# A change to a kernel

A Trainium2 kernel in Tile for eight cores. Each change is traced through the code before it is run; then its result is given, and at the end why.

## The inputs

From the reference program:

~~~python
kernel_name = 'mk_recurrent_d1_jaxref_r4_74a9dc'
~~~

The reference program's inputs, by name, type and shape, before any split over the cores:

~~~text
L0_attn_x: bfloat16 [8, 512, 256]
L0_attn_Wq: bfloat16 [256, 256]
L0_attn_bq: bfloat16 [256]
L0_attn_Wdown: bfloat16 [256, 64]
L0_attn_bdown: bfloat16 [64]
L0_attn_Wup: bfloat16 [64, 512]
L0_attn_bup: bfloat16 [512]
L0_attn_Wout: bfloat16 [256, 256]
L0_attn_bout: bfloat16 [256]
L0_ffn_W_qkv: bfloat16 [256, 768]
L0_ffn_b_qkv: bfloat16 [768]
L0_ffn_W_gate: bfloat16 [256, 8]
L0_ffn_b_gate: bfloat16 [8]
L0_ffn_W_experts: bfloat16 [8, 256, 256]
L0_ffn_b_experts: bfloat16 [8, 256]
~~~

## The kernel

This version passes the check below.

~~~python
import ml_dtypes
import numpy as np
import concourse.bass as bass
import concourse.tile as tile
from concourse import mybir
from concourse.libnrt import (
    PhysicalAddress,
    get_dma_mask_from_physical,
    logical_to_physical_core_id,
)
_N_CORES = 8
F32 = mybir.dt.float32
BF16 = mybir.dt.bfloat16
ACTF = mybir.ActivationFunctionType
ALU = mybir.AluOpType
AX = mybir.AxisListType
ENG = mybir.EngineType
T, D, H, HD, E, DL = 512, 256, 16, 16, 8, 64
NT = T // 128
NG = 4
def input_shard_spec():
    return {"L0_attn_x": (("core_a", "core_b", "hbm"), None, None)}
def _view(t, off, dims):
    b = t[:] if not isinstance(t, bass.AP) else t
    return bass.AP(b.tensor, b.offset + off, [b.ap[0], *[list(d) for d in dims]])
def _route(arm):
    base = arm.logical - arm.logical % 8
    phys = lambda r: logical_to_physical_core_id(base + r, arm.node_id_4, trn_type="TRN2")
    dst = phys(0)
    masks = [get_dma_mask_from_physical(phys(r), dst) for r in range(8)]
    return arm.logical % 8, masks, PhysicalAddress.from_phys(dst, node_id=arm.node_id_4)
def kernel(tc: tile.TileContext, ins: dict, outs: list) -> None:
    nc = tc.nc
    ins = {k: v[tuple(slice(None) for _ in v.shape)] for k, v in ins.items()}
    x_in = ins["L0_attn_x"][0]
    out = outs[0][:, :, :]
    ident_d = nc.inline_tensor(np.eye(128, dtype=np.float32).astype(ml_dtypes.bfloat16), name="ident_c")
    ind_d = nc.inline_tensor(np.repeat(np.eye(8, dtype=np.float32), 16, axis=0).astype(ml_dtypes.bfloat16), name="ind_c")
    with (
        tc.tile_pool(name="const", bufs=1) as cp,
        tc.tile_pool(name="work", bufs=2) as wp,
        tc.tile_pool(name="pp", bufs=4) as pp,
        tc.tile_pool(name="dram", bufs=1, space=bass.MemoryType.DRAM) as dp,
    ):
        recv = cp.tile([128, 8, NT, D], BF16, name="recv")
        with tc.collective(
            replica_groups=[list(range(8))], shared_outs=[recv[:]], sems=NT
        ) as cc:
            with tc.manual_schedule(engines={ENG.PE, ENG.SP}):
                _body(tc, nc, ins, x_in, out, ident_d, ind_d, cp, wp, pp, dp, recv, cc)
def _body(tc, nc, ins, x_in, out, ident_d, ind_d, cp, wp, pp, dp, recv, cc):
    pa = tc.tile_pool(name="pa", bufs=8, space=bass.MemoryType.PSUM)
    mp = pa.__enter__()
    x_sb = cp.tile([128, NT, D], BF16, name="x_sb")
    xv = x_in.rearrange("(t p) d -> p t d", p=128)
    nc.sync.dma_start(out=x_sb[:, 0:2, :], in_=xv[:, 0:2, :])
    nc.scalar.dma_start(out=x_sb[:, 2:4, :], in_=xv[:, 2:4, :])
    ident = cp.tile([128, 128], BF16, name="ident")
    nc.sync.dma_start(out=ident[:], in_=ident_d[:, :])
    wqkv = cp.tile([128, 2, 3 * D], BF16, name="wqkv")
    wqv = ins["L0_ffn_W_qkv"].rearrange("(k p) c -> p k c", p=128)
    nc.sync.dma_start(out=wqkv[:, 0, :], in_=wqv[:, 0, :])
    nc.scalar.dma_start(out=wqkv[:, 1, :], in_=wqv[:, 1, :])
    bqkv = cp.tile([1, 3 * D], BF16, name="bqkv")
    nc.scalar.dma_start(out=bqkv[:], in_=ins["L0_ffn_b_qkv"].unsqueeze(0))
    wg = cp.tile([128, 2, E], BF16, name="wg")
    nc.sync.dma_start(out=wg[:], in_=ins["L0_ffn_W_gate"].rearrange("(k p) c -> p k c", p=128))
    bg = cp.tile([128, E], BF16, name="bg")
    nc.sync.dma_start(out=bg[:], in_=ins["L0_ffn_b_gate"].unsqueeze(0).broadcast_to([128, E]))
    wdn = cp.tile([128, 2, DL], BF16, name="wdn")
    nc.sync.dma_start(out=wdn[:], in_=ins["L0_attn_Wdown"].rearrange("(k p) c -> p k c", p=128))
    bdn = cp.tile([1, DL], BF16, name="bdn")
    nc.sync.dma_start(out=bdn[:], in_=ins["L0_attn_bdown"].unsqueeze(0))
    wup = cp.tile([128, 2 * D], BF16, name="wup")
    nc.gpsimd.memset(wup[:], 0.0)
    nc.sync.dma_start(out=wup[0:DL, :], in_=ins["L0_attn_Wup"][:, :])
    nc.sync.dma_start(out=wup[DL:DL + 1, :], in_=ins["L0_attn_bup"].unsqueeze(0))
    wq = cp.tile([128, 2, D], BF16, name="wq")
    nc.sync.dma_start(out=wq[:], in_=ins["L0_attn_Wq"].rearrange("(k p) c -> p k c", p=128))
    bqb = cp.tile([128, D], BF16, name="bqb")
    nc.sync.dma_start(out=bqb[:], in_=ins["L0_attn_bq"].unsqueeze(0).broadcast_to([128, D]))
    we = cp.tile([128, 2, E, D], BF16, name="we")
    for k in range(2):
        nc.sync.dma_start(
            out=we[:, k, :, :],
            in_=ins["L0_ffn_W_experts"][:, k * 128:(k + 1) * 128, :].rearrange("e p f -> p e f"),
        )
    be = cp.tile([128, D], BF16, name="be")
    nc.gpsimd.memset(be[:], 0.0)
    nc.sync.dma_start(out=be[0:E, :], in_=ins["L0_ffn_b_experts"][:, :])
    nc.sync.dma_start(out=be[32:33, :], in_=ins["L0_ffn_b_qkv"][2 * D:3 * D].unsqueeze(0))
    wo = cp.tile([128, 2, D], BF16, name="wo")
    nc.sync.dma_start(out=wo[:], in_=ins["L0_attn_Wout"].rearrange("(k p) c -> p k c", p=128))
    bo = cp.tile([128, D], BF16, name="bo")
    nc.sync.dma_start(out=bo[:], in_=ins["L0_attn_bout"].unsqueeze(0).broadcast_to([128, D]))
    ones = cp.tile([1, 1], BF16, name="ones")
    nc.vector.memset(ones[:], 1.0)
    eps = cp.tile([128, 1], F32, name="eps")
    nc.vector.memset(eps[:], 1e-5)
    kbd = [cp.tile([128, T // 16, 128], BF16, name=f"kbd{i}") for i in range(2)]
    vbd = [cp.tile([128, T // 16, 128], BF16, name=f"vbd{i}") for i in range(2)]
    warm = cp.tile([128, 512], BF16, name="warm")
    nc.vector.memset(warm[:], 0.0)
    nc.vector.memset(kbd[0][:], 0.0)
    ind = cp.tile([128, 8], BF16, name="ind")
    nc.gpsimd.dma_start(out=ind[:], in_=ind_d[:, :])
    latT = cp.tile([128, T], BF16, name="latT")
    nc.gpsimd.memset(latT[DL:128, :], 0.0)
    nc.gpsimd.memset(latT[DL:DL + 1, :], 1.0)
    vF = cp.tile([128, NT, H, HD + 1], BF16, name="vF")
    nc.gpsimd.memset(vF[:, :, :, HD:HD + 1], 1.0)
    cT = cp.tile([128, T], BF16, name="cT")
    nc.gpsimd.memset(cT[:], 0.0)
    nc.gpsimd.memset(cT[32:33, :], 1.0)
    io = cp.tile([128, E], F32, name="io")
    for e in range(E):
        nc.gpsimd.memset(io[:, e:e + 1], float(e))
    for z in (vbd[0], kbd[1], vbd[1]):
        nc.gpsimd.memset(z[:], 0.0)
    wps = mp.tile([128, 512], F32, name="wps", tag="b")
    for _ in range(13):
        nc.tensor.matmul(wps[:], lhsT=warm[:, 0:128], rhs=warm[:], start=True, stop=True)
    st = cp.tile([128, NT, 6], F32, name="st")
    mv = cp.tile([128, NT, 2], F32, name="mv")
    sd = cp.tile([128, NT], F32, name="sd")
    rstd = cp.tile([128, NT], F32, name="rstd")
    xn = cp.tile([128, NT, D], BF16, name="xn")
    xnT = cp.tile([128, 2, T], BF16, name="xnT")
    nc.scalar.activation(out=sd[:, 0:1], in_=eps[:], func=ACTF.Sqrt)
    for hf in range(2):
        h2 = slice(2 * hf, 2 * hf + 2)
        for t in (2 * hf, 2 * hf + 1):
            nc.vector.bn_stats(out=st[:, t, :], in_=x_sb[:, t, :])
            nc.vector.bn_aggr(out=mv[:, t, :], in_=st[:, t, :])
        nc.scalar.activation(out=sd[:, h2], in_=mv[:, h2, 1], func=ACTF.Sqrt, bias=eps[:, 0:1])
    edum = cp.tile([128, 1], F32, name="edum")
    nc.scalar.activation(out=edum[:], in_=sd[:, 3:4], func=ACTF.Exp, scale=0.0)
    def ln(hf):
        h2 = slice(2 * hf, 2 * hf + 2)
        nc.vector.reciprocal(out=rstd[:, h2], in_=sd[:, h2])
        pt = mp.tile([128, 2, 512], BF16, name="pt", tag="b")
        for t in (2 * hf, 2 * hf + 1):
            nc.vector.tensor_scalar(
                out=xn[:, t, :], in0=x_sb[:, t, :], scalar1=mv[:, t, 0:1], scalar2=rstd[:, t:t + 1],
                op0=ALU.subtract, op1=ALU.mult,
            )
            for k in range(2):
                nc.tensor.transpose(
                    out=pt[:, k, (t % 2) * 128:(t % 2 + 1) * 128], in_=xn[:, t, k * 128:(k + 1) * 128],
                    identity=ident[:]
                )
        nc.vector.tensor_copy(out=xnT[:, :, hf * 256:hf * 256 + 256], in_=pt[:, :, 0:256])
    def head(g, j):
        o, b = divmod(g, 2)
        return 8 * b + 2 * j + o
    bF = cp.tile([128, 4], F32, name="bF")
    bd = cp.tile([DL, 1], F32, name="bd")
    def biases():
        pbq = mp.tile([128, 512], F32, name="pbq", tag="b")
        for b in range(2):
            for i in range(2):
                nc.tensor.matmul(pbq[:, 2 * b + i:2 * b + i + 1],
                                 lhsT=bqkv[0:1, i * D + 128 * b:i * D + 128 * b + 128], rhs=ones[0:1, 0:1],
                                 start=True, stop=True)
        nc.tensor.matmul(pbq[0:DL, 8:9], lhsT=bdn[0:1, :], rhs=ones[0:1, 0:1], start=True, stop=True)
        nc.vector.tensor_copy(out=bF[:], in_=pbq[:, 0:4])
        nc.vector.tensor_copy(out=bd[:], in_=pbq[0:DL, 8:9])
    qkF = [cp.tile([128, 2, T], BF16, name=f"qkF{g}") for g in range(NG)]
    def projF(b, lo, hi):
        cs = slice(lo, hi)
        for i in range(2):
            ps = mp.tile([128, 512], F32, name="ps", tag="b")
            for k in range(2):
                nc.tensor.matmul(ps[:, 0:hi - lo], lhsT=wqkv[:, k, i * D + 128 * b:i * D + 128 * b + 128],
                                 rhs=xnT[:, k, cs], start=(k == 0), stop=(k == 1))
            bias = bF[:, 2 * b + i:2 * b + i + 1]
            if i == 1:
                nc.scalar.activation(out=qkF[b][:, i, cs], in_=ps[:, 0:hi - lo], func=ACTF.Identity, bias=bias)
            else:
                nc.vector.tensor_scalar(out=qkF[b][:, i, cs], in0=ps[:, 0:hi - lo], scalar1=bias, scalar2=None,
                                        op0=ALU.add)
        if hi == T:
            nc.sync.dma_start(out=qkF[2 + b][0:112, :, :], in_=qkF[b][16:128, :, :])
    def projVF(t2):
        ps = mp.tile([128, 512], F32, name="ps", tag="b")
        for t in (2 * t2, 2 * t2 + 1):
            for k in range(2):
                nc.tensor.matmul(
                    ps[:, (t % 2) * D:(t % 2 + 1) * D], lhsT=xnT[:, k, t * 128:(t + 1) * 128],
                    rhs=wqkv[:, k, 2 * D:3 * D], start=(k == 0), stop=(k == 1),
                )
        nc.vector.tensor_copy(
            out=vF[:, 2 * t2:2 * t2 + 2, :, 0:HD], in_=ps[:].rearrange("p (t h d) -> p t h d", t=2, h=H)
        )
    moe_sb = cp.tile([128, NT, D], F32, name="moe_sb")
    s_sb = cp.tile([128, NT, D], F32, name="s_sb")
    acc = {}
    def scores(us, sc):
        for kt in range(NT):
            for i, (c, g, j) in enumerate(us):
                r = slice(32 * j, 32 * j + 16)
                nc.tensor.matmul(
                    sc[:, i, kt * 128:(kt + 1) * 128], lhsT=qkF[g][r, 1, kt * 128:(kt + 1) * 128],
                    rhs=qkF[g][r, 0, c * 128:(c + 1) * 128], start=True, stop=True,
                )
    def pvmul(us, p):
        for i, (c, g, j) in enumerate(us):
            if c not in acc:
                acc[c] = [accp.tile([128, H, HD + 1], F32, name="accF", tag="acc"), 0]
            a = acc[c][0]
            h = head(g, j)
            for kt in range(NT):
                nc.tensor.matmul(a[:, h, :], lhsT=p[:, i, kt * 128:(kt + 1) * 128], rhs=vF[:, kt, h, :],
                                 start=(kt == 0), stop=(kt == NT - 1))
            acc[c][1] += 1
            if acc[c][1] == H:
                fin1(c)
    zt = {}
    def fin1(c):
        a = acc[c][0]
        rec = wp.tile([128, H], F32, name="recF")
        nc.vector.reciprocal(out=rec[:], in_=a[:, :, HD])
        z = cp.tile([128, D], F32, name=f"z{c}")
        nc.vector.tensor_tensor(out=z[:].rearrange("p (h d) -> p h d", h=H), in0=a[:, :, 0:HD],
                                in1=rec[:].unsqueeze(2).broadcast_to([128, H, HD]), op=ALU.mult)
        zt[c] = z
    def fin2(c):
        z = zt[c]
        nc.vector.tensor_tensor(out=z[:], in0=z[:], in1=moe_sb[:, c, :], op=ALU.add)
        th = wp.tile([128, D], F32, name="th")
        nc.scalar.activation(out=th[:], in_=z[:], func=ACTF.Tanh, scale=0.5)
        u = wp.tile([128, D], F32, name="u")
        nc.vector.tensor_tensor(out=u[:], in0=z[:], in1=s_sb[:, c, :], op=ALU.mult)
        w = wp.tile([128, D], F32, name="w")
        nc.vector.scalar_tensor_tensor(out=w[:], in0=th[:], scalar=1.0, in1=u[:], op0=ALU.add, op1=ALU.mult)
        y = cp.tile([128, D], BF16, name=f"y{c}")
        nc.vector.tensor_tensor(out=y[:], in0=w[:], in1=x_sb[:, c, :], op=ALU.add)
        send(c, y)
    def send(c, y):
        for arm in tc.SwitchCoreId([ENG.Pool]):
            rank, masks, dst = _route(arm)
            cc.remote_dma(
                recv[:, rank, c, :], y[:], remote_sem=cc.sems[c], pid=dst.pnc, routing_id=dst.rid,
                dma_engine_mask=masks[rank],
            )
    def store(c):
        ov = out.rearrange("r (c p) d -> c p r d", p=128)
        for arm in tc.SwitchCoreId([ENG.Pool, ENG.SP]):
            rank, masks, dst = _route(arm)
            if rank == 0:
                cc.wait_inc(cc.sems[c], sum(m.bit_count() for m in masks), acquire=[recv[:, :, c, :]])
                nc.sync.dma_start(out=ov[c], in_=recv[:, :, c, :])
    NB = T // 8
    bo2 = cp.tile([128, D], F32, name="bo2")
    nc.gpsimd.tensor_scalar(out=bo2[:], in0=bo[:], scalar1=0.5, scalar2=None, op0=ALU.mult)
    qd = cp.tile([128, NT, HD, H], BF16, name="qd")
    kd = cp.tile([128, NT, HD, H], BF16, name="kd")
    vn = cp.tile([128, NT, H, HD], BF16, name="vn")
    qD = dp.tile([T, D], BF16, name="qD")
    kD = dp.tile([T, D], BF16, name="kD")
    vD = dp.tile([T, D], BF16, name="vD")
    oD = dp.tile([T, D], BF16, name="oD")
    dD = dp.tile([T, H], F32, name="dD")
    qx = [cp.tile([128, NB // 2, H], BF16, name=f"qx{i}") for i in range(2)]
    def lat(hf):
        cs = slice(hf * 256, hf * 256 + 256)
        pl = mp.tile([128, 512], F32, name="pl", tag="b")
        for k in range(2):
            nc.tensor.matmul(pl[0:DL, 0:256], lhsT=wdn[:, k, :], rhs=xnT[:, k, cs], start=(k == 0), stop=(k == 1))
        nc.vector.tensor_scalar(out=latT[0:DL, cs], in0=pl[0:DL, 0:256], scalar1=bd[:, 0:1], scalar2=None, op0=ALU.add)
    def L_proj(t):
        ts_ = slice(t * 128, (t + 1) * 128)
        pk = mp.tile([128, 512], F32, name="pk", tag="b")
        nc.tensor.matmul(pk[:], lhsT=latT[:, ts_], rhs=wup[:], start=True, stop=True)
        pkv = pk[:].rearrange("p (g d) -> p g d", g=H)
        nc.scalar.copy(out=kd[:, t, :, :], in_=pkv[:, :, 0:16].rearrange("p g d -> p d g"))
        nc.scalar.copy(out=vn[:, t, :, :], in_=pkv[:, :, 16:32])
        pq = mp.tile([128, 512], F32, name="pq", tag="b")
        for k in range(2):
            nc.tensor.matmul(pq[:, 0:D], lhsT=xnT[:, k, ts_], rhs=wq[:, k, :], start=(k == 0), stop=(k == 1))
        nc.vector.tensor_tensor(
            out=qd[:, t, :, :], in0=pq[:, 0:D].rearrange("p (h d) -> p d h", h=H),
            in1=bqb[:].rearrange("p (h d) -> p d h", h=H), op=ALU.add,
        )
    def L_shuffle(hf):
        rows, tt = slice(hf * 256, hf * 256 + 256), slice(2 * hf, 2 * hf + 2)
        n = slice(hf * (NB // 2), (hf + 1) * (NB // 2))
        for sb, dr in ((kd, kD), (qd, qD), (vn, vD)):
            nc.sync.dma_start(out=dr[rows, :].rearrange("(t p) c -> p t c", p=128),
                              in_=sb[:, tt, :, :].rearrange("p t a b -> p t (a b)"))
        for eng, dr, bd_ in ((nc.sync, kD, kbd), (nc.gpsimd, vD, vbd)):
            src = dr[rows, :].rearrange("(n t) (d g) -> t d n g", t=8, d=16)
            for t8 in range(8):
                eng.dma_start(out=bd_[hf][16 * t8:16 * t8 + 16, :, 16 * t8:16 * t8 + 16], in_=src[t8])
            if dr is kD:
                nc.sync.dma_start(out=qx[hf][:], in_=qD[rows, :].rearrange("(n t) (d h) -> (t d) n h", t=8, d=16))
    et, dn = {}, {}
    def L_scores(hf):
        ps = mp.tile([128, NB // 2, H], F32, name="psS", tag="b")
        for n in range(NB // 2):
            nc.tensor.matmul(ps[:, n, :], lhsT=kbd[hf][:, n, :], rhs=qx[hf][:, n, :], start=True, stop=True)
        et[hf] = wp.tile([128, NB // 2, H], BF16, name="et")
        nc.scalar.activation(out=et[hf][:], in_=ps[:], func=ACTF.Exp, scale=0.25)
    def L_den(hf):
        rows = slice(hf * 256, hf * 256 + 256)
        pd = mp.tile([128, NB // 2, H], F32, name="psD", tag="b")
        nc.tensor.matmul(pd[0:8].rearrange("p n h -> p (n h)"), lhsT=ind[:], rhs=et[hf][:].rearrange("p n h -> p (n h)"),
                         start=True, stop=True)
        dS = wp.tile([8, NB // 2, H], F32, name="dS")
        nc.vector.tensor_copy(out=dS[:], in_=pd[0:8])
        nc.sync.dma_start(out=dD[rows, :].rearrange("(n t) h -> t n h", t=8), in_=dS[:])
    def L_pv(hf):
        rows = slice(hf * 256, hf * 256 + 256)
        po = mp.tile([128, NB // 2, H], F32, name="psO", tag="b")
        for n in range(NB // 2):
            nc.tensor.matmul(po[:, n, :], lhsT=vbd[hf][:, n, :], rhs=et[hf][:, n, :], start=True, stop=True)
        oS = wp.tile([128, NB // 2, H], BF16, name="oS")
        nc.vector.tensor_copy(out=oS[:], in_=po[:])
        nc.sync.dma_start(out=oD[rows, :].rearrange("(n t) (d h) -> (t d) n h", t=8, d=16), in_=oS[:])
        dt_ = wp.tile([128, 2, H], F32, name="dt")
        nc.sync.dma_start(out=dt_[:], in_=dD[rows, :].rearrange("(t p) h -> p t h", p=128))
        ot = wp.tile([128, 2, HD, H], BF16, name="ot")
        nc.sync.dma_start(out=ot[:].rearrange("p t d h -> p t (d h)"), in_=oD[rows, :].rearrange("(t p) c -> p t c", p=128))
        dn[hf] = [dt_, ot]
    def L_tr(hf):
        dt_, ot = dn[hf]
        rc = wp.tile([128, 2, H], F32, name="rcL")
        nc.vector.reciprocal(out=rc[:], in_=dt_[:])
        o = wp.tile([128, 2, H, HD], BF16, name="oL")
        po = mp.tile([128, 2, 2, 256], BF16, name="po", tag="b")
        for i in range(2):
            nc.vector.tensor_tensor(out=o[:, i, :, :].rearrange("p h d -> p d h"), in0=ot[:, i, :, :],
                                    in1=rc[:, i, :].unsqueeze(1).broadcast_to([128, HD, H]), op=ALU.mult)
            for k in range(2):
                nc.tensor.transpose(out=po[:, i, k, 0:128], in_=_view(o, i * D + k * 128, [[1, 128]]), identity=ident[:])
        oT = wp.tile([128, 2, 2, 128], BF16, name="oT")
        nc.vector.tensor_copy(out=oT[:], in_=po[:, :, :, 0:128])
        dn[hf] = oT
    def L_out(hf):
        oT = dn[hf]
        pso = mp.tile([128, 2, D], F32, name="pso", tag="b")
        for i in range(2):
            for k in range(2):
                nc.tensor.matmul(pso[:, i, :], lhsT=oT[:, i, k, :], rhs=wo[:, k, :], start=(k == 0), stop=(k == 1))
        nc.vector.scalar_tensor_tensor(
            out=s_sb[:, 2 * hf:2 * hf + 2, :], in0=pso[:], scalar=0.5,
            in1=bo2[:].unsqueeze(1).broadcast_to([128, 2, D]), op0=ALU.mult, op1=ALU.add,
        )
    def gating1():
        pg = mp.tile([128, 512], F32, name="pg", tag="b")
        for t in range(NT):
            for k in range(2):
                nc.tensor.matmul(pg[:, t * E:(t + 1) * E], lhsT=xnT[:, k, t * 128:(t + 1) * 128],
                                 rhs=wg[:, k, :], start=(k == 0), stop=(k == 1))
        lg = cp.tile([128, NT, E], F32, name="lg")
        nc.vector.tensor_tensor(
            out=lg[:], in0=pg[:, 0:NT * E].rearrange("p (t e) -> p t e", t=NT),
            in1=bg[:].unsqueeze(1).broadcast_to([128, NT, E]), op=ALU.add,
        )
        m8 = cp.tile([128, NT, E], F32, name="m8")
        i8 = cp.tile([128, NT, E], mybir.dt.uint32, name="i8")
        for t in range(NT):
            nc.vector.max(out=m8[:, t, :], in_=lg[:, t, :])
            nc.vector.max_index(out=i8[:, t, :], in_max=m8[:, t, :], in_values=lg[:, t, :])
        idx = cp.tile([128, NT, 2], F32, name="idx")
        nc.vector.tensor_copy(out=idx[:], in_=i8[:, :, 0:2])
        dl = cp.tile([128, NT, E], F32, name="dl")
        nc.vector.tensor_tensor(out=dl[:], in0=lg[:], in1=m8[:, :, 0:1].broadcast_to([128, NT, E]), op=ALU.subtract)
        eg = cp.tile([128, NT, E], F32, name="eg")
        nc.scalar.activation(out=eg[:], in_=dl[:], func=ACTF.Exp)
        sg = cp.tile([128, NT], F32, name="sg")
        nc.vector.tensor_reduce(out=sg[:], in_=eg[:], axis=AX.X, op=ALU.add)
        rg = cp.tile([128, NT], F32, name="rg")
        nc.vector.reciprocal(out=rg[:], in_=sg[:])
        mk = cp.tile([128, NT, 2, E], F32, name="mk")
        iob = io[:].unsqueeze(1).broadcast_to([128, NT, E])
        for i in range(2):
            nc.vector.tensor_tensor(out=mk[:, :, i, :], in0=iob, in1=idx[:, :, i:i + 1].broadcast_to([128, NT, E]),
                                    op=ALU.is_equal)
        nc.gpsimd.tensor_tensor(out=mk[:, :, 0, :], in0=mk[:, :, 0, :], in1=mk[:, :, 1, :], op=ALU.add)
        nc.gpsimd.tensor_tensor(out=eg[:], in0=eg[:], in1=rg[:].unsqueeze(2).broadcast_to([128, NT, E]), op=ALU.mult)
        cb = cp.tile([128, NT, E], BF16, name="cb")
        nc.gpsimd.tensor_tensor(out=cb[:], in0=eg[:], in1=mk[:, :, 0, :], op=ALU.mult)
        return cb
    def gating2(cb):
        pc = mp.tile([128, 1024], BF16, name="pc", tag="b")
        for t in range(NT):
            nc.tensor.transpose(out=pc[0:E, t * 128:(t + 1) * 128], in_=cb[:, t, :], identity=ident[:])
        nc.vector.tensor_copy(out=cT[0:E, :], in_=pc[0:E, 0:T])
        cd = dp.tile([E, T], BF16, name="cd")
        nc.sync.dma_start(out=cd[:], in_=cT[0:E, :])
        cbc = cp.tile([128, E, T], BF16, name="cbc")
        nc.sync.dma_start(out=cbc[:], in_=cd[:].unsqueeze(0).broadcast_to([128, E, T]))
        return cT, cbc
    st_moe = {}
    def moe_xs(e0):
        cT, cbc = st_moe["c"]
        if e0 == 0:
            st_moe["xs"] = cp.tile([128, E, 2, T], BF16, name="xs")
        xs = st_moe["xs"]
        for e in (e0, e0 + 1):
            nc.vector.tensor_tensor(
                out=xs[:, e, :, :], in0=xnT[:], in1=cbc[:, e, :].unsqueeze(1).broadcast_to([128, 2, T]), op=ALU.mult
            )
    def moe_mm(t, part):
        cT, xs = st_moe["c"][0], st_moe["xs"]
        ts_ = slice(t * 128, (t + 1) * 128)
        if part == 0:
            st_moe[t] = mp.tile([128, 512], F32, name="pm", tag="b")
            nc.tensor.matmul(st_moe[t][:, 0:D], lhsT=cT[:, ts_], rhs=be[:], start=True, stop=False)
        pm = st_moe[t]
        for e in range(4 * part, 4 * part + 4):
            for k in range(2):
                nc.tensor.matmul(pm[:, 0:D], lhsT=xs[:, e, k, ts_], rhs=we[:, k, e, :],
                                 start=False, stop=(e == E - 1 and k == 1))
        if part == 1:
            nc.vector.tensor_copy(out=moe_sb[:, t, :], in_=pm[:, 0:D])
    for _ in range(1):
        ln(0)
        ln(1)
        biases()
        projF(0, 0, 256)
        lat(0)
        projF(0, 256, T)
        cb = gating1()
        L_proj(0)
        lat(1)
        L_proj(1)
        L_shuffle(0)
        projF(1, 0, T)
        projVF(0)
        st_moe["c"] = gating2(cb)
        L_proj(2)
        L_proj(3)
        L_shuffle(1)
        projVF(1)
    pa.__exit__(None, None, None)
    with (
        tc.tile_pool(name="sc", bufs=2, space=bass.MemoryType.PSUM, reuse_waits="tile") as scp,
        tc.tile_pool(name="acc", bufs=1, space=bass.MemoryType.PSUM, reuse_waits="tile") as accp,
        tc.tile_pool(name="misc", bufs=1, space=bass.MemoryType.PSUM, reuse_waits="tile") as mp,
    ):
        units = [(c, g, j) for c in range(NT) for g in range(NG) for j in range(4)]
        groups = [units[0:2]] + [units[i:i + 3] for i in range(2, 62, 3)] + [units[62:64]]
        bg = {}
        def at(i, *fns):
            bg.setdefault(i, []).extend(fns)
        for i in range(4):
            at(i, lambda i=i: moe_xs(2 * i))
        at(3, lambda: L_scores(0))
        at(4, lambda: L_den(0))
        at(5, lambda: L_pv(0))
        at(6, lambda: moe_mm(0, 0))
        at(7, lambda: moe_mm(0, 1))
        at(8, lambda: L_scores(1))
        at(9, lambda: L_den(1))
        at(10, lambda: L_pv(1))
        at(11, lambda: moe_mm(1, 0))
        at(12, lambda: moe_mm(1, 1))
        at(13, lambda: L_tr(0))
        at(14, lambda: L_out(0), lambda: fin2(0), lambda: fin2(1), lambda: store(0), lambda: store(1))
        at(15, lambda: moe_mm(2, 0))
        at(16, lambda: moe_mm(2, 1))
        at(17, lambda: L_tr(1))
        at(18, lambda: L_out(1))
        at(19, lambda: moe_mm(3, 0), lambda: fin2(2), lambda: store(2))
        at(20, lambda: moe_mm(3, 1))
        n = len(groups)
        sct, pt = {}, {}
        def sc_(i):
            sct[i] = scp.tile([128, 3, T], F32, name="scores", tag="sc")
            scores(groups[i], sct[i])
        sc_(0)
        for i in range(n):
            m = len(groups[i])
            pt[i] = pp.tile([128, 3, T], BF16, name="p")
            nc.scalar.activation(out=pt[i][:, 0:m, :], in_=sct[i][:, 0:m, :], func=ACTF.Exp, scale=0.25)
            if i + 1 < n:
                sc_(i + 1)
            for fn in bg.get(i, ()):
                fn()
            if i:
                pvmul(groups[i - 1], pt[i - 1])
        pvmul(groups[n - 1], pt[n - 1])
        fin2(3)
        store(3)
~~~

## The check

Each version is built for the chip and then run in the instruction-level simulator with its race detector on. The run must end, and the outputs must be finite and agree with the reference within bounds. A version can fail by a data race, a semaphore race, a deadlock, NaN or inf, wrong values, a read of memory that it has not written, or a refusal by the build. The simulator fills memory that was never written with NaN and refuses most reads of bytes that still belong to an earlier tile. Tile gives a tile its slot at its first write; tiles of one tag take their slots in the order in which the code first writes them, while other ready work may be reordered; a deadlock over slots is found when the kernel is built.

## Change 1, to the kernel above

~~~diff
--- before.py
+++ after.py
@@ -44,7 +44,7 @@
     ):
         recv = cp.tile([128, 8, NT, D], BF16, name="recv")
         with tc.collective(
-            replica_groups=[list(range(8))], shared_outs=[recv[:]], sems=NT
+            replica_groups=[list(range(8))], shared_outs=[recv[:]], sems=NT + 1
         ) as cc:
             with tc.manual_schedule(engines={ENG.PE, ENG.SP}):
                 _body(tc, nc, ins, x_in, out, ident_d, ind_d, cp, wp, pp, dp, recv, cc)
@@ -118,7 +118,7 @@
     for z in (vbd[0], kbd[1], vbd[1]):
         nc.gpsimd.memset(z[:], 0.0)
     wps = mp.tile([128, 512], F32, name="wps", tag="b")
-    for _ in range(13):
+    for _ in range(10):
         nc.tensor.matmul(wps[:], lhsT=warm[:, 0:128], rhs=warm[:], start=True, stop=True)
     st = cp.tile([128, NT, 6], F32, name="st")
     mv = cp.tile([128, NT, 2], F32, name="mv")
@@ -213,43 +213,59 @@
                 nc.tensor.matmul(a[:, h, :], lhsT=p[:, i, kt * 128:(kt + 1) * 128], rhs=vF[:, kt, h, :],
                                  start=(kt == 0), stop=(kt == NT - 1))
             acc[c][1] += 1
-            if acc[c][1] == H:
-                fin1(c)
-    zt = {}
-    def fin1(c):
-        a = acc[c][0]
-        rec = wp.tile([128, H], F32, name="recF")
-        nc.vector.reciprocal(out=rec[:], in_=a[:, :, HD])
-        z = cp.tile([128, D], F32, name=f"z{c}")
-        nc.vector.tensor_tensor(out=z[:].rearrange("p (h d) -> p h d", h=H), in0=a[:, :, 0:HD],
-                                in1=rec[:].unsqueeze(2).broadcast_to([128, H, HD]), op=ALU.mult)
-        zt[c] = z
-    def fin2(c):
-        z = zt[c]
-        nc.vector.tensor_tensor(out=z[:], in0=z[:], in1=moe_sb[:, c, :], op=ALU.add)
+            if c < NT - 1:
+                if acc[c][1] == H:
+                    fin1(c, 0, H)
+            elif acc[c][1] == H // 2:
+                fin1(c, 0, H // 2)
+                fin2(c, 0, H // 2)
+                store(c, 0, H // 2)
+            elif acc[c][1] == H:
+                fin1(c, H // 2, H)
+                fin2(c, H // 2, H)
+                store(c, H // 2, H)
+    zs = [cp.tile([128, D], F32, name=f"z{c}") for c in range(NT)]
+    ys = [cp.tile([128, D], BF16, name=f"y{c}") for c in range(NT)]
+    def fin1(c, h0, h1):
+        with tc.high_priority():
+            a = acc[c][0]
+            n = h1 - h0
+            rec = wp.tile([128, H], F32, name="recF")
+            nc.vector.reciprocal(out=rec[:, 0:n], in_=a[:, h0:h1, HD])
+            nc.vector.tensor_tensor(
+                out=zs[c][:, h0 * HD:h1 * HD].rearrange("p (h d) -> p h d", h=n), in0=a[:, h0:h1, 0:HD],
+                in1=rec[:, 0:n].unsqueeze(2).broadcast_to([128, n, HD]), op=ALU.mult,
+            )
+    def fin2(c, h0=0, h1=H):
+        cs = slice(h0 * HD, h1 * HD)
+        n = (h1 - h0) * HD
+        z, y = zs[c][:, cs], ys[c][:, cs]
+        nc.vector.tensor_tensor(out=z, in0=z, in1=moe_sb[:, c, cs], op=ALU.add)
         th = wp.tile([128, D], F32, name="th")
-        nc.scalar.activation(out=th[:], in_=z[:], func=ACTF.Tanh, scale=0.5)
+        nc.scalar.activation(out=th[:, 0:n], in_=z, func=ACTF.Tanh, scale=0.5)
         u = wp.tile([128, D], F32, name="u")
-        nc.vector.tensor_tensor(out=u[:], in0=z[:], in1=s_sb[:, c, :], op=ALU.mult)
+        nc.vector.tensor_tensor(out=u[:, 0:n], in0=z, in1=s_sb[:, c, cs], op=ALU.mult)
         w = wp.tile([128, D], F32, name="w")
-        nc.vector.scalar_tensor_tensor(out=w[:], in0=th[:], scalar=1.0, in1=u[:], op0=ALU.add, op1=ALU.mult)
-        y = cp.tile([128, D], BF16, name=f"y{c}")
-        nc.vector.tensor_tensor(out=y[:], in0=w[:], in1=x_sb[:, c, :], op=ALU.add)
-        send(c, y)
-    def send(c, y):
+        nc.vector.scalar_tensor_tensor(out=w[:, 0:n], in0=th[:, 0:n], scalar=1.0, in1=u[:, 0:n], op0=ALU.add, op1=ALU.mult)
+        nc.vector.tensor_tensor(out=y, in0=w[:, 0:n], in1=x_sb[:, c, cs], op=ALU.add)
+        send(c, cs)
+    def sem_of(c, cs):
+        return cc.sems[c + (cs.start > 0)]
+    def send(c, cs):
         for arm in tc.SwitchCoreId([ENG.Pool]):
             rank, masks, dst = _route(arm)
             cc.remote_dma(
-                recv[:, rank, c, :], y[:], remote_sem=cc.sems[c], pid=dst.pnc, routing_id=dst.rid,
+                recv[:, rank, c, cs], ys[c][:, cs], remote_sem=sem_of(c, cs), pid=dst.pnc, routing_id=dst.rid,
                 dma_engine_mask=masks[rank],
             )
-    def store(c):
+    def store(c, h0=0, h1=H):
+        cs = slice(h0 * HD, h1 * HD)
         ov = out.rearrange("r (c p) d -> c p r d", p=128)
         for arm in tc.SwitchCoreId([ENG.Pool, ENG.SP]):
             rank, masks, dst = _route(arm)
             if rank == 0:
-                cc.wait_inc(cc.sems[c], sum(m.bit_count() for m in masks), acquire=[recv[:, :, c, :]])
-                nc.sync.dma_start(out=ov[c], in_=recv[:, :, c, :])
+                cc.wait_inc(sem_of(c, cs), sum(m.bit_count() for m in masks), acquire=[recv[:, :, c, cs]])
+                nc.sync.dma_start(out=ov[c][:, :, cs], in_=recv[:, :, c, cs])
     NB = T // 8
     bo2 = cp.tile([128, D], F32, name="bo2")
     nc.gpsimd.tensor_scalar(out=bo2[:], in0=bo[:], scalar1=0.5, scalar2=None, op0=ALU.mult)
@@ -295,27 +311,24 @@
             if dr is kD:
                 nc.sync.dma_start(out=qx[hf][:], in_=qD[rows, :].rearrange("(n t) (d h) -> (t d) n h", t=8, d=16))
     et, dn = {}, {}
-    def L_scores(hf):
-        ps = mp.tile([128, NB // 2, H], F32, name="psS", tag="b")
+    def L_scores(hf, sc):
         for n in range(NB // 2):
-            nc.tensor.matmul(ps[:, n, :], lhsT=kbd[hf][:, n, :], rhs=qx[hf][:, n, :], start=True, stop=True)
+            nc.tensor.matmul(sc[:, 0, n * H:(n + 1) * H], lhsT=kbd[hf][:, n, :], rhs=qx[hf][:, n, :], start=True, stop=True)
+    def L_exp(hf, sc):
         et[hf] = wp.tile([128, NB // 2, H], BF16, name="et")
-        nc.scalar.activation(out=et[hf][:], in_=ps[:], func=ACTF.Exp, scale=0.25)
-    def L_den(hf):
+        nc.scalar.activation(out=et[hf][:].rearrange("p n h -> p (n h)"), in_=sc[:, 0, :], func=ACTF.Exp, scale=0.25)
+    def L_pv(hf, sc):
+        nc.tensor.matmul(sc[0:8, 1, :], lhsT=ind[:], rhs=et[hf][:].rearrange("p n h -> p (n h)"), start=True, stop=True)
+        for n in range(NB // 2):
+            nc.tensor.matmul(sc[:, 0, n * H:(n + 1) * H], lhsT=vbd[hf][:, n, :], rhs=et[hf][:, n, :], start=True, stop=True)
+    def L_ev(hf, sc):
         rows = slice(hf * 256, hf * 256 + 256)
-        pd = mp.tile([128, NB // 2, H], F32, name="psD", tag="b")
-        nc.tensor.matmul(pd[0:8].rearrange("p n h -> p (n h)"), lhsT=ind[:], rhs=et[hf][:].rearrange("p n h -> p (n h)"),
-                         start=True, stop=True)
         dS = wp.tile([8, NB // 2, H], F32, name="dS")
-        nc.vector.tensor_copy(out=dS[:], in_=pd[0:8])
+        nc.scalar.copy(out=dS[:].rearrange("p n h -> p (n h)"), in_=sc[0:8, 1, :])
+        oS = wp.tile([128, NB // 2, H], BF16, name="oS")
+        with tc.high_priority():
+            nc.vector.tensor_copy(out=oS[:].rearrange("p n h -> p (n h)"), in_=sc[:, 0, :])
         nc.sync.dma_start(out=dD[rows, :].rearrange("(n t) h -> t n h", t=8), in_=dS[:])
-    def L_pv(hf):
-        rows = slice(hf * 256, hf * 256 + 256)
-        po = mp.tile([128, NB // 2, H], F32, name="psO", tag="b")
-        for n in range(NB // 2):
-            nc.tensor.matmul(po[:, n, :], lhsT=vbd[hf][:, n, :], rhs=et[hf][:, n, :], start=True, stop=True)
-        oS = wp.tile([128, NB // 2, H], BF16, name="oS")
-        nc.vector.tensor_copy(out=oS[:], in_=po[:])
         nc.sync.dma_start(out=oD[rows, :].rearrange("(n t) (d h) -> (t d) n h", t=8, d=16), in_=oS[:])
         dt_ = wp.tile([128, 2, H], F32, name="dt")
         nc.sync.dma_start(out=dt_[:], in_=dD[rows, :].rearrange("(t p) h -> p t h", p=128))
@@ -377,10 +390,10 @@
         for i in range(2):
             nc.vector.tensor_tensor(out=mk[:, :, i, :], in0=iob, in1=idx[:, :, i:i + 1].broadcast_to([128, NT, E]),
                                     op=ALU.is_equal)
-        nc.gpsimd.tensor_tensor(out=mk[:, :, 0, :], in0=mk[:, :, 0, :], in1=mk[:, :, 1, :], op=ALU.add)
-        nc.gpsimd.tensor_tensor(out=eg[:], in0=eg[:], in1=rg[:].unsqueeze(2).broadcast_to([128, NT, E]), op=ALU.mult)
+        nc.vector.tensor_tensor(out=mk[:, :, 0, :], in0=mk[:, :, 0, :], in1=mk[:, :, 1, :], op=ALU.add)
+        nc.vector.tensor_tensor(out=eg[:], in0=eg[:], in1=rg[:].unsqueeze(2).broadcast_to([128, NT, E]), op=ALU.mult)
         cb = cp.tile([128, NT, E], BF16, name="cb")
-        nc.gpsimd.tensor_tensor(out=cb[:], in0=eg[:], in1=mk[:, :, 0, :], op=ALU.mult)
+        nc.vector.tensor_tensor(out=cb[:], in0=eg[:], in1=mk[:, :, 0, :], op=ALU.mult)
         return cb
     def gating2(cb):
         pc = mp.tile([128, 1024], BF16, name="pc", tag="b")
@@ -440,47 +453,50 @@
         tc.tile_pool(name="acc", bufs=1, space=bass.MemoryType.PSUM, reuse_waits="tile") as accp,
         tc.tile_pool(name="misc", bufs=1, space=bass.MemoryType.PSUM, reuse_waits="tile") as mp,
     ):
-        units = [(c, g, j) for c in range(NT) for g in range(NG) for j in range(4)]
+        units = [(c, g, j) for c in range(NT) for g in ((0, 1, 2, 3) if c < NT - 1 else (0, 2, 1, 3)) for j in range(4)]
         groups = [units[0:2]] + [units[i:i + 3] for i in range(2, 62, 3)] + [units[62:64]]
+        items = [("F", u) for u in groups]
+        for pos, it in ((5, ("A", 0)), (8, ("B", 0)), (11, ("A", 1)), (14, ("B", 1))):
+            items.insert(pos, it)
         bg = {}
         def at(i, *fns):
             bg.setdefault(i, []).extend(fns)
         for i in range(4):
             at(i, lambda i=i: moe_xs(2 * i))
-        at(3, lambda: L_scores(0))
-        at(4, lambda: L_den(0))
-        at(5, lambda: L_pv(0))
         at(6, lambda: moe_mm(0, 0))
         at(7, lambda: moe_mm(0, 1))
-        at(8, lambda: L_scores(1))
-        at(9, lambda: L_den(1))
-        at(10, lambda: L_pv(1))
-        at(11, lambda: moe_mm(1, 0))
-        at(12, lambda: moe_mm(1, 1))
-        at(13, lambda: L_tr(0))
-        at(14, lambda: L_out(0), lambda: fin2(0), lambda: fin2(1), lambda: store(0), lambda: store(1))
-        at(15, lambda: moe_mm(2, 0))
-        at(16, lambda: moe_mm(2, 1))
-        at(17, lambda: L_tr(1))
-        at(18, lambda: L_out(1))
-        at(19, lambda: moe_mm(3, 0), lambda: fin2(2), lambda: store(2))
-        at(20, lambda: moe_mm(3, 1))
-        n = len(groups)
+        at(9, lambda: moe_mm(1, 0))
+        at(10, lambda: moe_mm(1, 1))
+        at(12, lambda: moe_mm(2, 0))
+        at(13, lambda: moe_mm(2, 1))
+        at(15, lambda: L_tr(0))
+        at(16, lambda: L_out(0), lambda: fin2(0), lambda: fin2(1), lambda: store(0), lambda: store(1))
+        at(17, lambda: moe_mm(3, 0))
+        at(18, lambda: moe_mm(3, 1))
+        at(19, lambda: L_tr(1))
+        at(20, lambda: L_out(1))
+        at(22, lambda: fin2(2), lambda: store(2))
+        n = len(items)
         sct, pt = {}, {}
-        def sc_(i):
+        def mm(i):
+            kind, u = items[i]
             sct[i] = scp.tile([128, 3, T], F32, name="scores", tag="sc")
-            scores(groups[i], sct[i])
-        sc_(0)
+            {"F": scores, "A": L_scores, "B": L_pv}[kind](u, sct[i])
+        def act(i):
+            kind, u = items[i]
+            if kind == "F":
+                m = len(u)
+                pt[i] = pp.tile([128, 3, T], BF16, name="p")
+                nc.scalar.activation(out=pt[i][:, 0:m, :], in_=sct[i][:, 0:m, :], func=ACTF.Exp, scale=0.25)
+            else:
+                (L_exp if kind == "A" else L_ev)(u, sct[i])
+        mm(0)
         for i in range(n):
-            m = len(groups[i])
-            pt[i] = pp.tile([128, 3, T], BF16, name="p")
-            nc.scalar.activation(out=pt[i][:, 0:m, :], in_=sct[i][:, 0:m, :], func=ACTF.Exp, scale=0.25)
+            act(i)
             if i + 1 < n:
-                sc_(i + 1)
+                mm(i + 1)
             for fn in bg.get(i, ()):
                 fn()
-            if i:
-                pvmul(groups[i - 1], pt[i - 1])
-        pvmul(groups[n - 1], pt[n - 1])
-        fin2(3)
-        store(3)
+            if i and items[i - 1][0] == "F":
+                pvmul(items[i - 1][1], pt[i - 1])
+        pvmul(items[n - 1][1], pt[n - 1])
~~~

### Trace

1. The hunks, in the diff's order.
 - `sems=NT + 1`: the collective gets five semaphores, indices 0 to 4.
 - Warm-up: 10 matmuls into `wps`, where there were 13.
 - `pvmul`, `fin1`, `fin2`: chunk c=3 finishes in two head halves. `zs` and `ys` are made up front, and `fin1` runs under `tc.high_priority()`.
 - `sem_of`, `send`, `store`: column slice `cs`, and semaphore c or c+1.
 - `L_scores`, `L_exp`, `L_pv`, `L_ev`: their PSUM moves from pool misc, tag "b", to the "sc" tiles, banks 0 and 1 of each three-bank tile. `L_den` is merged in.
 - `gating1`: three `tensor_tensor` instructions go from GpSimd to Vector.
 - Driver: `groups` becomes `items` (26 entries), `bg` is renumbered, and c=3 takes g in the order 0, 2, 1, 3.

2. Warm-up. `wps` is never read, so its count feeds no value. Closed.

3. Item positions. There are 1 + 20 + 1 = 22 groups. The inserts at 5, 8, 11, 14 give F0..F4 at 0..4, A0 at 5, F5 and F6 at 6 and 7, B0 at 8, F7 and F8 at 9 and 10, A1 at 11, F9 and F10 at 12 and 13, B1 at 14, and Fk at k+4 from F11 on. F21 is item 25. `mm(i)` runs at trip i-1, `act(i)` at trip i, `pvmul` of item i at trip i+1. Are A and B skipped in `pvmul`? `items[i - 1][0] == "F"` skips them, and the closing call takes item 25, an F. All 64 units are consumed once.

4. Does every Python name exist when used? `et[0]` is set by `act(5)` and read by `mm(8)` at trip 7. `et[1]` is set by `act(11)` and read by `mm(14)` at trip 13. `dn[0]` is set at `act(8)` and used at trip 15; `dn[1]` is set at `act(14)` and used at trip 19. Each `L_out` follows its `L_tr` by one trip. Closed.

5. Are `zs`, `moe_sb` and `s_sb` written before `fin2` reads them?
 - c=0 and c=1: unit 31 lies in F10 (units 29..31), item 13, so `fin1(1)` is at trip 14. `moe_mm(1, 1)` is at 10. `L_out(0)` precedes `fin2(0)` in the list of trip 16.
 - c=2: unit 47 opens F16, item 20, so `fin1(2)` is at trip 21. `moe_mm(2, 1)` is at 13, `L_out(1)` at 20, `fin2(2)` at 22.
 - c=3, first half: its eighth unit is 55, the last of F18 (53..55), item 22, `pvmul` at trip 23. `moe_mm(3, 1)` is at 18 and `L_out(1)` at 20.

 Every reader comes after its writer in code order, so Tile draws the dependency.

6. Are heads 0..7 complete at count 8? `head` gives 8b+2j+o. For g=0, (o,b)=(0,0) gives 0, 2, 4, 6; g=2 gives (1,0), hence 1, 3, 5, 7. The last eight units, g=1 and g=3, give 8..15. The old order 0, 1, 2, 3 would have left odd heads unwritten, but the new one is used exactly for c=3. Chunks below 3 still finish at 16.

7. The half read of `accF`. Vector reads `a[:, 0:8, :]` while TensorE next writes head 8 in the same bank (16*17*4 = 1088 bytes). Is that a collision? The Trainium skill's PSUM page says two engines in one bank and quadrant at once raise an error, even on disjoint columns. Both accesses go through one Tile tensor, and Tile serializes same-bank pairs of two engines, so the matmul waits for `fin1`. Does head 8's `start=True` disturb heads 0..7? It clears bits, not data, and those heads receive no further matmul. Each head's four `kt` matmuls are adjacent, so no open group is cut.

8. PSUM space: "sc" 2 x 3 banks, acc 1, misc 1, total 8. Unchanged. Within an A tile, 32 matmuls write `sc[:, 0, n*16:(n+1)*16]`, that is columns 0..511, one bank, and `L_exp` reads exactly these. A B tile writes `sc[0:8, 1, :]` and bank 0; `L_ev` reads exactly `sc[0:8, 1, :]` and `sc[:, 0, :]`. Bank 2 and partitions 8..127 of bank 1 are not read. Scalar reads bank 1 and Vector bank 0, so those do not collide.

9. Slot deadlock on "sc"? Tile i+1 takes the slot of tile i-1. `mm(10)`, at trip 9, needs B0 (item 8) released, which needs the Scalar copy and the Vector copy of `L_ev(0)`. Their inputs are matmuls of `mm(8)`, earlier on TensorE. Their outputs `dS` and `oS` have two slots and two uses in all. `mm(7)` needs A0 released by `L_exp`, whose `et` also has two slots. No cycle.

10. Misc slot, bufs=1. `pm` opens at 6, 9, 12, 17 and closes at 7, 10, 13, 18; `po` is at 15 and 19, `pso` at 16 and 20. No other "b" tile is first written between a `pm`'s halves. The accumulation of `pm` is unbroken.

11. SP order, manual. `L_ev(1)`'s DMAs are emitted at trip 14 and `store(0)`'s wait at trip 16, so a wait on other cores cannot hold back `ot` or `dt_`. After trip 16 SP carries only stores. Could Pool hold back a send behind a store's wait? On rank 0 the wait needs only sends whose `fin2` comes earlier, and other ranks do not wait in these arms. The lower half's wait can precede the upper half's send without a cycle.

12. Semaphores. `sem_of` gives 0, 1, 2, 3 for slices starting at 0, and 4 for c=3 with start 128. Five exist. Can the upper half's increments satisfy the lower wait? Different semaphores. Each wait expects the sum of the eight mask bit counts, and one `remote_dma` per rank increments each semaphore, so the count is as before. `acquire` names `recv[:, :, c, cs]`, the same region the store reads, and the halves are disjoint.

13. Shapes and operands. For a half, `n` is 8 in `fin1` (z slice 128 columns) and 128 in `fin2`. `th`, `u`, `w` are written and read over `0:n`. The outer `n = len(items)` is not seen inside functions that bind their own `n`. The send's source `ys[3][:, 0:128]` is disjoint from the later write of columns 128..255. `ov[c][:, :, cs]` and `recv[:, :, c, cs]` are both [128, 8, 128]. Scalar may read PSUM, and `scalar.copy` into an F32 SBUF tile is legal.

14. Gating on Vector: all operands are SBUF, `mk` and `eg` are updated in place at equal positions, and `cb` is written once before `gating2`. Tile adds the same-engine waits that the Vector page of the Trainium skill calls for. Closed.

15. Priority. `high_priority` may move `fin1` and the `oS` copy ahead of other Vector work, but their dependencies on matmuls stay. `recF` is written in code order with two slots that Vector itself releases. How the builder ranks such instructions is not printed; only an order violating dependencies would matter.

16. Weighing. No step ended in a fault. The riskiest new access is the Vector read of heads 0..7 of `accF` while heads 8..15 are still to be accumulated in that bank; it is made right by `for g in ((0, 1, 2, 3) if c < NT - 1 else (0, 2, 1, 3))` together with Tile's bank tracking. The split semaphores are next, closed by `sems=NT + 1`. The forecast is a pass, the remaining doubt being unprinted builder behaviour around the collective and the priorities.

Verdict before the run: it passes the check (chance of passing: 86 in 100).

### Result

The version passed the check.

## Why change 1 passed

A near version read memory that it had not written, or went out of bounds:

~~~text
concourse.bass_interp.WorkerFailure: Worker process crashed during simulation: 1 (exit code 1), 2 (exit code 1), 3 (exit code 1), 4 (exit code 1), 5 (exit code 1), 6 (exit code 1), 7 (exit code 1), 8 (exit code 1)
Worker 1 raised RuntimeError: Attempt to read data for sbuf tensor z2_224 (id: 51) accessed memory that's uninitialized
(The other workers' errors are in this exception's `raised`, and on stderr.)
~~~

From that version to this one:

~~~diff
--- before.py
+++ after.py
@@ -476,5 +476,5 @@
         at(19, lambda: L_tr(1))
         at(20, lambda: L_out(1))
-        at(21, lambda: fin2(2), lambda: store(2))
+        at(22, lambda: fin2(2), lambda: store(2))
         n = len(items)
         sct, pt = {}, {}
~~~

The version passes because each `fin2(c)` is emitted after the `fin1(c)` that writes `zs[c]`; this order comes from the code.

Among the chunks whose `fin2` is a callback, the narrowest is chunk 2. Its last unit, 47, opens F16 (units 47 to 49), which is item 20. In each trip the loop runs `for fn in bg.get(i, ()): fn()` before `pvmul(items[i - 1][1], pt[i - 1])`. So `pvmul` of item 20, and with it `fin1(2, 0, H)`, comes at the end of trip 21. `at(22, lambda: fin2(2), lambda: store(2))` puts the reader one trip later, and Tile can then order the read after the write.

The near version had `at(21, lambda: fin2(2), lambda: store(2))`. There the callbacks of trip 21 precede that trip's `pvmul`, so `in0=z` in `fin2(2)` reads columns no instruction has yet written. Its message names `z2_224` as uninitialized, which fits `zs[2]`, named `z2`. Because `zs` is made up front, the Python name existed and nothing failed earlier.

The early half of chunk 3 is kept right by the order `(0, 2, 1, 3)`: heads 0 to 7 are complete at count 8.

The trace in hindsight. Step 5 decided it: `fin1(2)` at trip 21, `fin2(2)` at 22; the recount agrees, and the near version confirms the one-trip margin. Step 16 instead ranked the shared `accF` bank as riskiest, a place the near run does not test.

Step 11 rested on a guess in "Could Pool hold back a send behind a store's wait?": `cc.wait_inc` only declares a coming count, and by default it executes nothing and holds no engine; the store's later read of `recv` waits.

The pass settles step 15's priority doubt and step 16's doubt about the collective for the simulator; neither for the chip.

To carry over. When callbacks are renumbered in a software-pipelined loop, compute the trip in which the producer is emitted and check whether callbacks run before or after it within that trip, above all when the tile is now created up front and no missing name would expose an early read.
